# A change to a kernel

A Trainium2 kernel in raw Bass. Each change is traced through the code before it is run; then its result is given, and at the end why.

## The inputs

From the reference program:

~~~python
kernel_name = 'mk_recurrent_d1_jaxref_r8_578c39'
_drawn_inputs = setup_inputs
def setup_inputs(seed: int=0):
    np.random.seed(seed)
    _w = jnp.asarray
    def _L0_attn_setup():
        import jax, jax.numpy as jnp
        import numpy as np
        EMB = 512
        HEADS = 32
        SCALE = 4
        D = EMB // HEADS
        HKV = HEADS // SCALE
        B, S = (2, 256)
        key = jax.random.key(seed)
        ks = jax.random.split(key, 7)
        std = 0.02
        return {'x': jax.random.normal(ks[0], (B, S, EMB), jnp.float32), 'Wq': jax.random.normal(ks[1], (EMB, D, HEADS), jnp.float32) * std, 'bq': jnp.zeros((D, HEADS), jnp.float32), 'Wk': jax.random.normal(ks[2], (EMB, D, HKV), jnp.float32) * std, 'bk': jnp.zeros((D, HKV), jnp.float32), 'Wv': jax.random.normal(ks[3], (EMB, D, HKV), jnp.float32) * std, 'bv': jnp.zeros((D, HKV), jnp.float32)}
    _L0_attn_in = _L0_attn_setup()
    def _L0_ffn_setup():
        import jax, jax.numpy as jnp
        import numpy as np
        RMS_EPS = 1e-05
        key = jax.random.key(seed)
        k1, k2, k3, k4 = jax.random.split(key, 4)
        B, S, H, I = (1, 256, 512, 1792)
        x = jax.random.normal(k1, (B, S, H), dtype=jnp.float32)
        ln_w = jnp.ones((H,), dtype=jnp.float32)
        gate_w = jax.random.normal(k2, (I, H), dtype=jnp.float32) * 0.02
        up_w = jax.random.normal(k3, (I, H), dtype=jnp.float32) * 0.02
        down_w = jax.random.normal(k4, (H, I), dtype=jnp.float32) * 0.02
        return {'x': x, 'ln_w': ln_w, 'gate_w': gate_w, 'up_w': up_w, 'down_w': down_w}
    _L0_ffn_in = _L0_ffn_setup()
    _d = {'L0_attn_x': _L0_attn_in['x'], 'L0_attn_Wq': _L0_attn_in['Wq'], 'L0_attn_bq': _L0_attn_in['bq'], 'L0_attn_Wk': _L0_attn_in['Wk'], 'L0_attn_bk': _L0_attn_in['bk'], 'L0_attn_Wv': _L0_attn_in['Wv'], 'L0_attn_bv': _L0_attn_in['bv'], 'L0_ffn_ln_w': _L0_ffn_in['ln_w'], 'L0_ffn_gate_w': _L0_ffn_in['gate_w'], 'L0_ffn_up_w': _L0_ffn_in['up_w'], 'L0_ffn_down_w': _L0_ffn_in['down_w']}
    _x0 = _d['L0_attn_x']
    _d['L0_attn_x'] = jax.random.normal(jax.random.fold_in(jax.random.key(seed), 1), (1, 2048, 512), dtype=_x0.dtype)
    del _x0
    return _d
def setup_inputs(seed=0):
    import zlib
    import numpy as np
    out = dict(_drawn_inputs(seed))
    spreads = {'L0_attn_bq': (0.0, 0.8),
     'L0_attn_bk': (0.0, 0.8),
     'L0_attn_bv': (0.0, 0.8),
     'L0_ffn_ln_w': (1.0, 0.6)}
    factors = {'L0_attn_Wq': 8.0,
     'L0_attn_Wk': 8.0,
     'L0_attn_Wv': 6.936,
     'L0_ffn_gate_w': 7.871,
     'L0_ffn_up_w': 6.824,
     'L0_ffn_down_w': 6.811}
    for name, (base, spread) in spreads.items():
        noise = np.random.default_rng([zlib.crc32(name.encode()), seed]).standard_normal(out[name].shape)
        drawn = base * np.exp(spread * noise) if base else spread * noise
        out[name] = jnp.asarray(drawn.astype(out[name].dtype))
    for name, factor in factors.items():
        out[name] = (out[name] * factor).astype(out[name].dtype)
    return out
~~~

## The kernel

This version passes the check below. Lines that stand in the diff are not repeated here, as marked.

~~~python
from contextlib import ExitStack
import concourse.bass as bass
from concourse import mybir
F32 = mybir.dt.float32
F32R = mybir.dt.float32r
ALU = mybir.AluOpType
ACT = mybir.ActivationFunctionType
X = mybir.AxisListType.X
P = 128
EPS = 1e-5
D = 16
HKV = 8
REP = 4
QKV = 3 * D * HKV
DG = D * HKV
HALF = D // 2
def build(nc, x, wq, bq, wk, bk, wv, bv, lnw, gate, up, down, out):
    T, E = x.shape
    K = E // P
    TILES = T // P
    TB = 512
    J = TB // P
    NB = T // TB
    NI = gate.shape[0]
    PHASES = 2
    S = NI // PHASES
    LAST = PHASES * NB - 1
# ... lines 28 to 36 stand in the diff
        def ps(name, shape):
            return ctx.enter_context(nc.psum_tensor(name, shape, F32))
        def sem(name):
            return ctx.enter_context(nc.semaphore(name))
        gate_hi, gate_lo = sb("gate_hi", [P, S, K, P], F32R), sb("gate_lo", [P, S, K, P], F32R)
        up_hi, up_lo = sb("up_hi", [P, S, K, P], F32R), sb("up_lo", [P, S, K, P], F32R)
        down_hi, down_lo = sb("down_hi", [P, S, E], F32R), sb("down_lo", [P, S, E], F32R)
        wqkv_hi, wqkv_lo = sb("wqkv_hi", [P, K, QKV], F32R), sb("wqkv_lo", [P, K, QKV], F32R)
        raw = sb("raw", [P, RAW * 3, E])
        fin = raw[:, 0:J, :]
        z = sb("z", [P, J, E])
        zT_raw = sb("zT_raw", [P, K, TB])
        zT_hi, zT_lo = sb("zT_hi", [P, K, TB], F32R), sb("zT_lo", [P, K, TB], F32R)
        h = sb("h", [P, 2, TB])
        h_hi, h_lo = sb("h_hi", [P, 2, TB], F32R), sb("h_lo", [P, 2, TB], F32R)
        y_part = sb("y_part", [P, TILES * E])
        attn = sb("attn", [P, TILES * DG])
        qkv = sb("qkv", [P, A, QKV])
        prod = sb("prod", [P, HALF * DG])
        scores = sb("scores", [P, A, D * D])
        row_max, row_sum = sb("row_max", [P, A, D]), sb("row_sum", [P, A, D])
        row_inv = sb("row_inv", [P, A, D])
        bias = sb("bias", [P, QKV])
# ... lines 60 to 73 stand in the diff
        gate_ps = ps("gate_ps", [P, TB])
        up_ps = ps("up_ps", [P, 2, TB])
        y_ps = ps("y_ps", [P, J, E])
        aux_ps = ps("aux_ps", [P, 512])
        x_first = [sem(f"x_first{j}") for j in range(J)]
# ... lines 79 to 105 stand in the diff
            for j in range(J):
                sp.dma_start(z[:, j, :], x_blocks[0, :, j, :]).then_inc(x_first[j], 16)
            def load_step(step, r):
                for n, w in enumerate((gate, up, down)):
# ... lines 110 to 117 stand in the diff
            def load_fin_x(n):
                wait(sp, w_lo_done, 3 * NI) if isinstance(n, int) else sp.wait_ge(fin_stored, 16 * J * n)
                src = x_blocks[bass.ds(n, 1)].rearrange("a p j e -> (a p) j e")
                sp.dma_start(fin, src).then_inc(fin_x_loaded, 16)
            def store(n):
                dst = out_tiles[bass.ds(n, 1)].rearrange("a p j e -> (a p) j e")
                for j in range(J):
                    sp.wait_ge(fin_done, J * n + j + 1)
                    sp.dma_start(dst[:, j, :], fin[:, j, :]).then_inc(fin_stored, 16)
            load_fin_x(0)
            store(0)
            with sp.Fori(1, NB) as n:
                load_fin_x(n)
                store(n)
            sp.wait_ge(fin_stored, 16 * TILES)
        @block.gpsimd
# ... lines 134 to 174 stand in the diff
                for n, (lhsT, rhs) in enumerate(pairs):
                    last = pe.matmul(acc, lhsT, rhs, start=start and n == 0,
                                     stop=stop and n == len(pairs) - 1)
                return last
            def expand(w_hi, w_lo, step, blk, first_step):
                pairs = []
                for k in range(K):
                    pairs += [(w_hi[:, step, k, :], zT_hi[:, k, :]), (w_hi[:, step, k, :], zT_lo[:, k, :]),
                              (w_lo[:, step, k, :], zT_hi[:, k, :])]
                return pairs
            def gate_product(blk, phase, i):
                pe.wait_ge(w_lo_done, 3 * (S * phase + i) + 1)
                wait(pe, silu_done, S * blk + i)
# ... lines 188 to 213 stand in the diff
                pairs = []
                for k in range(K):
                    pairs += [(zT_hi[:, k, t], wqkv_hi[:, k, :]), (zT_hi[:, k, t], wqkv_lo[:, k, :]),
                              (zT_lo[:, k, t], wqkv_hi[:, k, :])]
                product(aux_ps[:, 0:QKV], pairs, True, True).then_inc(qkv_done, 1)
            def transpose_tile(dst, blk, j):
                pe.wait_ge(z_done, J * blk + j + 1)
                for k in range(K):
                    last = pe.transpose(dst[:, k * P:(k + 1) * P], z[:, j, k * P:(k + 1) * P], ident[:])
# ... lines 223 to 249 stand in the diff
            with pe.Fori(NB, LAST) as blk:
                one_block(blk, 1)
            one_block(LAST, 1, last=True)
# ... lines 253 to 292 stand in the diff
                    if first and i + 1 < S:
                        weights_hi(phase, i + 1)
                    wait(act, h_lo_done, slot_free(blk, i))
                    act.wait_ge(gate_done, S * blk + i + 1)
                    act.activation(h[:, i % 2, :], gate_ps[:], ACT.Silu).then_inc(silu_done, 1)
# ... lines 298 to 336 stand in the diff
                one_block(blk, 1, before=1)
            one_block(LAST, 1, last=True, before=1)
# ... lines 339 to 358 stand in the diff
                        dve.wait_ge(x_first[j], 16)
                    elif j == 0:
# ... lines 361 to 371 stand in the diff
            def zT_lo_chunk(blk, k):
# ... lines 373 to 382 stand in the diff
                def step(instruction):
                    count[0] = count[0] + 1
                    instruction.then_inc(attn_step, 1)
                    dve.wait_ge(attn_step, count[0])
                return step
            def attn_scores(blk, a):
                step = attn_chain(blk, 6 * a)
                dve.wait_ge(qkv_in_sbuf, A * blk + a + 1)
                q = qkv[:, a, 0:DG].rearrange("p (d g) -> p d g", g=HKV)
                k = qkv[:, a, DG:2 * DG].rearrange("p (e g) -> p e g", g=HKV)
                pr = prod[:].rearrange("p (d e g) -> p d e g", e=D, g=HKV)
                s = scores[:, a, :].rearrange("p (d e) -> p d e", e=D)
                for d in (0, HALF):
                    step(dve.tensor_tensor(pr, q[:, d:d + HALF, :].unsqueeze(2).to_broadcast([P, HALF, D, HKV]),
# ... lines 397 to 406 stand in the diff
                e = scores[:, a, :].rearrange("p (d e) -> p d e", e=D)
                v = qkv[:, a, 2 * DG:].rearrange("p (g e) -> p g e", e=D)
                pr = prod[:].rearrange("p (d g e) -> p d g e", g=HKV, e=D)
                o = attn[:, bass.ds(tile * DG, DG)].rearrange("p (d g) -> p d g", g=HKV)
                for d in (0, HALF):
                    step(dve.tensor_tensor(pr, e[:, d:d + HALF, :].unsqueeze(2).to_broadcast([P, HALF, HKV, D]),
                                           v.unsqueeze(1).to_broadcast([P, HALF, HKV, D]), ALU.mult))
                    step(dve.tensor_reduce(o[:, d:d + HALF, :], pr, X, ALU.add))
# ... lines 415 to 423 stand in the diff
                n = blk - 1 - NB
                tile = J * n + j
                y = y_part[:, bass.ds(tile * E, E)]
                s = attn[:, bass.ds(tile * DG, DG)].unsqueeze(2).to_broadcast([P, DG, REP])
                y3 = y.rearrange("p (s r) -> p s r", r=REP)
                dve.wait_ge(y_gate_done, tile + 1)
                dve.tensor_tensor(y3, y3, s, ALU.mult).then_inc(gated_done, 1)
                if j == 0:
# ... lines 432 to 437 stand in the diff
                for i in range(S):
                    if first and i + 1 < S:
                        weights_lo(phase, i + 1)
                    dve.wait_ge(silu_done, S * blk + i + 1)
                    dve.wait_ge(up_done, S * blk + i + 1)
                    dve.tensor_tensor(h[:, i % 2, :], h[:, i % 2, :], up_ps[:, i % 2, :], ALU.mult)\
                       .then_inc(h_done, 1)
                    dve.wait_ge(h_hi_done, S * blk + i + 1)
# ... lines 446 to 490 stand in the diff
            weights_lo(1, 0)
            one_block(NB, 1, first=True)
# ... lines 493 to 501 stand in the diff
    import concourse.bacc as bacc
    from concourse.bass_utils import run_bass_kernel_spmd
    _, T, E = L0_attn_x.shape
    I = L0_ffn_gate_w.shape[0]
    def expand(w):
        return np.asarray(w).reshape(I // P, P, E // P, P).transpose(0, 3, 2, 1).reshape(I // P, P, E)
    arrays = {
        "x": np.asarray(L0_attn_x).reshape(T, E),
        "wq": np.asarray(L0_attn_Wq).reshape(E, -1),
        "bq": np.asarray(L0_attn_bq).reshape(-1),
        "wk": np.asarray(L0_attn_Wk).reshape(E, -1),
        "bk": np.asarray(L0_attn_bk).reshape(-1),
        "wv": np.asarray(L0_attn_Wv).transpose(0, 2, 1).reshape(E, -1),
        "bv": np.asarray(L0_attn_bv).T.reshape(-1),
        "lnw": np.asarray(L0_ffn_ln_w).reshape(E // P, P).T,
        "gate": expand(L0_ffn_gate_w),
        "up": expand(L0_ffn_up_w),
        "down": np.asarray(L0_ffn_down_w).T.reshape(I // P, P, E),
    }
    arrays = {name: np.ascontiguousarray(a) for name, a in arrays.items()}
    nc = bacc.Bacc("TRN2", target_bir_lowering=False, num_devices=1)
    args = [nc.dram_tensor(name, a.shape, mybir.dt.from_np(a.dtype), kind="ExternalInput").ap()
            for name, a in arrays.items()]
    out = nc.dram_tensor("out", (T, E), F32, kind="ExternalOutput").ap()
    build(nc, *args, out)
    r = run_bass_kernel_spmd(nc, [arrays], core_ids=[0])
    return np.asarray(r.results[0]["out"]).reshape(1, T, E)
~~~

## The check

Each version is built for the chip and then run in the instruction-level simulator with its race detector on. The run must end, and the outputs must be finite and agree with the reference within bounds. A version can fail by a data race, a semaphore race, a deadlock, NaN or inf, wrong values, a read of memory that it has not written, or a refusal by the build. The simulator fills memory that was never written with NaN and refuses most reads of bytes that still belong to an earlier tile.

## Change 1, to the kernel above

~~~diff
--- before.py
+++ after.py
@@ -28,9 +28,12 @@
     A = J // PHASES
     RAW = 2
     ATT = 13 * A
-    TRANSPOSE_STEP = 3
+    QKV_STEP = 1
+    TRANSPOSE_STEP = QKV_STEP + A
+    assert J == K and TRANSPOSE_STEP + J - 1 == S - 1
     x_blocks = x.rearrange("(b j p) e -> b p j e", j=J, p=P)
     out_tiles = out.rearrange("(b j p) e -> b p j e", j=J, p=P)
+    zT_kept = nc.dram_tensor("zT_kept", [NB - 1, P, K * TB], F32).ap()
     with ExitStack() as ctx:
         def sb(name, shape, dt=F32):
             return ctx.enter_context(nc.sbuf_tensor(name, shape, dt))
@@ -60,14 +63,14 @@
         lnw_sb = sb("lnw_sb", [P, K])
         ident = sb("ident", [P, P])
         half = sb("half", [P, J])
-        eps = sb("eps", [P, J])
         minus_half = sb("minus_half", [P, J])
-        scratch = sb("scratch", [P, 2])
+        scratch = sb("scratch", [P, 3])
         stats = sb("stats", [P, J, 6])
         mean_var = sb("mean_var", [P, J, 2])
-        tmp = sb("tmp", [P, 3, J])
+        z_var, x_var = sb("z_var", [P, J]), sb("x_var", [P, J])
+        z_std, x_rstd = sb("z_std", [P, J]), sb("x_rstd", [P, J])
         z_scale = sb("z_scale", [P, J])
-        rms = sb("rms", [P, J])
+        rms = sb("rms", [P, TILES])
         wq_raw = y_part[:, 0:K * E].rearrange("p (k n) -> p k n", k=K)
         wqkv_raw = y_part[:, K * E:K * (E + QKV)].rearrange("p (k n) -> p k n", k=K)
         bq_raw = y_part[:, 8 * E:9 * E]
@@ -79,27 +82,33 @@
         x_loaded = sem("x_loaded")
         raw_loaded = [sem(f"raw_loaded{n}") for n in range(3 * RAW)]
         lnw_loaded, qkv_w_loaded, bias_loaded = sem("lnw_loaded"), sem("qkv_w_loaded"), sem("bias_loaded")
+        zT_stored, zT_loaded = sem("zT_stored"), sem("zT_loaded")
         fin_x_loaded, fin_stored = sem("fin_x_loaded"), sem("fin_stored")
         gate_done, up_done, down_done = sem("gate_done"), sem("up_done"), sem("down_done")
         qkv_done, transposed = sem("qkv_done"), sem("transposed")
         silu_done, h_hi_done = sem("silu_done"), sem("h_hi_done")
         zT_raw_done, zT_hi_done = sem("zT_raw_done"), sem("zT_hi_done")
-        w_hi_done, wqkv_hi_done = sem("w_hi_done"), sem("wqkv_hi_done")
+        w_scaled, w_hi_done, wqkv_hi_done = sem("w_scaled"), sem("w_hi_done"), sem("wqkv_hi_done")
+        table_loaded = sem("table_loaded")
         exp_done, y_gate_done = sem("exp_done"), sem("y_gate_done")
         h_done, h_lo_done, zT_lo_done = sem("h_done"), sem("h_lo_done"), sem("zT_lo_done")
         w_lo_done, wqkv_summed, wqkv_lo_done = sem("w_lo_done"), sem("wqkv_summed"), sem("wqkv_lo_done")
         bias_summed, qkv_in_sbuf = sem("bias_summed"), sem("qkv_in_sbuf")
         bn_done, stats_done, z_done = sem("bn_done"), sem("stats_done"), sem("z_done")
-        attn_step, scores_done = sem("attn_step"), sem("scores_done")
+        var_done, attn_step = sem("var_done"), sem("attn_step")
         gated_done, fin_done = sem("gated_done"), sem("fin_done")
         y_free = sem("y_free")
-        ident_zero, const_done, pool_step, scales_done = (
-            sem("ident_zero"), sem("const_done"), sem("pool_step"), sem("scales_done"))
+        ident_zero, const_done, pool_step = sem("ident_zero"), sem("const_done"), sem("pool_step")
+        z_scale_done, rms_done = sem("z_scale_done"), sem("rms_done")
         def wait(eng, s, value):
             if not isinstance(value, int) or value > 0:
                 eng.wait_ge(s, value)
         def slot_free(blk, i):
             return S * blk + i - 1 + (i == 0)
+        def y_whole(blk, j):
+            if isinstance(blk, int) and blk == LAST:
+                return J * (S * blk + S - 2) + (2 * J if j == J - 1 else J + j)
+            return J * (S * blk + S - 1) + j + 1
         block = ctx.enter_context(nc.Block())
         @block.sync
         def _(sp):
@@ -110,8 +119,11 @@
                     wait(sp, w_lo_done, 3 * (step - RAW) + n + 1)
                     src = w[bass.ds(step, 1)].rearrange("a p n -> (a p) n")
                     sp.dma_start(raw[:, 3 * r + n, :], src).then_inc(raw_loaded[3 * r + n], 16)
-            for r in range(RAW):
-                load_step(r, r)
+            load_step(0, 0)
+            sp.dma_start(wq_raw, wq.rearrange("(k p) n -> p k n", p=P)).then_inc(qkv_w_loaded, 16)
+            sp.dma_start(wqkv_raw[:, :, DG:2 * DG], wk.rearrange("(k p) n -> p k n", p=P)).then_inc(qkv_w_loaded, 16)
+            sp.dma_start(wqkv_raw[:, :, 2 * DG:], wv.rearrange("(k p) n -> p k n", p=P)).then_inc(qkv_w_loaded, 16)
+            load_step(1, 1)
             with sp.Fori(1, NI // RAW) as turn:
                 for r in range(RAW):
                     load_step(RAW * turn + r, r)
@@ -134,41 +146,42 @@
         def _(pool):
             pool.memset(ident[:], 0.0).then_inc(ident_zero, 1)
             pool.memset(half[:], 0.5).then_inc(const_done, 1)
-            pool.memset(eps[:], EPS).then_inc(const_done, 1)
             pool.memset(minus_half[:], -0.5).then_inc(const_done, 1)
             pool.wait_ge(ident_zero, 1)
             pool.affine_select(out=ident[:], in_=ident[:], compare_op=ALU.not_equal, fill=1.0, base=0,
                                pattern=[[-1, P]], channel_multiplier=1).then_inc(const_done, 1)
-            pool.wait_ge(const_done, 4)
-            def scales(blk):
-                STEPS = 7
-                var = mean_var[:, :, 1]
-                rstd, ms, r2 = tmp[:, 0, :], tmp[:, 1, :], tmp[:, 2, :]
-                count = [STEPS * blk]
-                def step(instruction):
-                    count[0] = count[0] + 1
-                    instruction.then_inc(pool_step, 1)
-                    pool.wait_ge(pool_step, count[0])
-                pool.wait_ge(stats_done, J * (blk + 1))
-                step(pool.tensor_tensor(ms, var, eps[:], ALU.add))
-                step(pool.tensor_tensor(rstd, ms, minus_half[:], ALU.pow))
-                step(pool.tensor_tensor(ms, var, rstd, ALU.mult))
-                step(pool.tensor_tensor(ms, ms, rstd, ALU.mult))
-                step(pool.tensor_tensor(ms, ms, eps[:], ALU.add))
-                step(pool.tensor_tensor(r2, ms, minus_half[:], ALU.pow))
-                step(pool.tensor_tensor(rms[:], ms, half[:], ALU.pow))
-                pool.tensor_tensor(z_scale[:], rstd, r2, ALU.mult).then_inc(scales_done, 1)
-            def next_block(blk, source):
+            pool.wait_ge(const_done, 3)
+            def scales(blk, source):
+                pool.wait_ge(var_done, 2 * (blk + 1))
+                pool.tensor_tensor(z_scale[:], z_var[:], minus_half[:], ALU.pow).then_inc(z_scale_done, 1)
+                pool.tensor_tensor(x_rstd[:], x_var[:], minus_half[:], ALU.pow).then_inc(pool_step, 1)
+                pool.tensor_tensor(z_std[:], z_var[:], half[:], ALU.pow).then_inc(pool_step, 1)
+                pool.wait_ge(pool_step, 2 * (blk + 1))
+                pool.tensor_tensor(rms[:, bass.ds(source * J, J)], x_rstd[:], z_std[:], ALU.mult)\
+                    .then_inc(rms_done, 1)
+            def next_x(blk, source):
                 pool.wait_ge(transposed, J * (blk + 1))
                 src = x_blocks[bass.ds(source, 1)].rearrange("a p j e -> (a p) j e")
                 pool.dma_start(z[:], src).then_inc(x_loaded, 16)
-                scales(blk + 1)
-            scales(0)
-            with pool.Fori(0, NB - 1) as blk:
-                next_block(blk, blk + 1)
-            next_block(NB - 1, 0)
+            def keep_zT(blk):
+                pool.wait_ge(zT_raw_done, J * blk)
+                dst = zT_kept[bass.ds(blk - 1, 1)].rearrange("a p n -> (a p) n")
+                pool.dma_start(dst, zT_raw[:].rearrange("p k t -> p (k t)")).then_inc(zT_stored, 16)
+            scales(0, 0)
+            next_x(0, 1)
+            scales(1, 1)
+            with pool.Fori(1, NB - 1) as blk:
+                next_x(blk, blk + 1)
+                keep_zT(blk)
+                scales(blk + 1, blk + 1)
+            next_x(NB - 1, 0)
+            keep_zT(NB - 1)
+            scales(NB, 0)
+            pool.wait_ge(zT_stored, 16 * (NB - 1))
             with pool.Fori(NB, LAST) as blk:
-                next_block(blk, blk - (NB - 1))
+                pool.wait_ge(zT_lo_done, K * (blk + 1))
+                src = zT_kept[bass.ds(blk - NB, 1)].rearrange("a p n -> (a p) n")
+                pool.dma_start(zT_raw[:].rearrange("p k t -> p (k t)"), src).then_inc(zT_loaded, 16)
         @block.tensor
         def _(pe):
             def product(acc, pairs, start, stop):
@@ -188,26 +201,32 @@
                 pairs = expand(gate_hi, gate_lo, i, blk, i == 0)
                 for k in range(K):
                     if i == 0:
-                        pe.wait_ge(zT_hi_done, K * blk + k + 1)
-                        pe.wait_ge(zT_lo_done, K * blk + k + 1)
+                        ready = K * blk + k + 1 if not isinstance(blk, int) or blk else K
+                        pe.wait_ge(zT_hi_done, ready)
+                        pe.wait_ge(zT_lo_done, ready)
                     last = product(gate_ps[:], pairs[3 * k:3 * k + 3], k == 0, k == K - 1)
                 last.then_inc(gate_done, 1)
             def up_product(blk, phase, i):
                 pe.wait_ge(w_lo_done, 3 * (S * phase + i) + 2)
                 wait(pe, h_done, slot_free(blk, i))
                 product(up_ps[:, i % 2, :], expand(up_hi, up_lo, i, blk, False), True, True).then_inc(up_done, 1)
-            def down_product(blk, phase, i):
+            def down_wait(blk, phase, i):
                 pe.wait_ge(w_lo_done, 3 * (S * phase + i) + 3)
                 pe.wait_ge(h_lo_done, S * blk + i + 1)
                 if i == 0:
                     wait(pe, y_free, J * blk)
+            def down_tile(i, j):
+                t = slice(j * P, (j + 1) * P)
+                pairs = [(h_hi[:, i % 2, t], down_hi[:, i, :]), (h_hi[:, i % 2, t], down_lo[:, i, :]),
+                         (h_lo[:, i % 2, t], down_hi[:, i, :])]
+                product(y_ps[:, j, :], pairs, i == 0, i == S - 1).then_inc(down_done, 1)
+            def down_product(blk, phase, i):
+                down_wait(blk, phase, i)
                 for j in range(J):
-                    t = slice(j * P, (j + 1) * P)
-                    pairs = [(h_hi[:, i % 2, t], down_hi[:, i, :]), (h_hi[:, i % 2, t], down_lo[:, i, :]),
-                             (h_lo[:, i % 2, t], down_hi[:, i, :])]
-                    last = product(y_ps[:, j, :], pairs, i == 0, i == S - 1)
-                last.then_inc(down_done, 1)
+                    down_tile(i, j)
             def qkv_product(blk, phase, a):
+                if isinstance(blk, int) and blk == 0 and a == 0:
+                    pe.wait_ge(wqkv_lo_done, 1)
                 if a:
                     pe.wait_ge(qkv_in_sbuf, A * blk + a)
                 t = slice((A * phase + a) * P, (A * phase + a + 1) * P)
@@ -223,27 +242,36 @@
                 last.then_inc(transposed, 1)
             def transpose_next(blk, j):
                 if j:
-                    pe.wait_ge(zT_raw_done, J * (blk + 1) + j)
+                    pe.wait_ge(zT_raw_done, J * blk + j)
                 else:
                     pe.wait_ge(qkv_in_sbuf, A * (blk + 1))
                 transpose_tile(aux_ps, blk + 1, j)
             def one_block(blk, phase, last=False):
                 for i in range(S):
                     gate_product(blk, phase, i)
-                    if i == S - 1 and not last:
+                    if i == S - 1 and phase == 0:
                         transpose_next(blk, J - 1)
                     up_product(blk, phase, i)
-                    if i < A:
-                        qkv_product(blk, phase, i)
-                    if TRANSPOSE_STEP <= i < S - 1 and not last:
+                    if QKV_STEP <= i < TRANSPOSE_STEP:
+                        qkv_product(blk, phase, i - QKV_STEP)
+                    if TRANSPOSE_STEP <= i < S - 1 and phase == 0:
                         transpose_next(blk, i - TRANSPOSE_STEP)
-                    if i:
+                    if i and not (last and i == S - 1):
                         down_product(blk, phase, i - 1)
-                down_product(blk, phase, S - 1)
-            pe.wait_ge(const_done, 4)
+                if not last:
+                    down_product(blk, phase, S - 1)
+                else:
+                    down_wait(blk, phase, S - 2)
+                    for j in range(J - 1):
+                        down_tile(S - 2, j)
+                    down_wait(blk, phase, S - 1)
+                    for j in range(J - 1):
+                        down_tile(S - 1, j)
+                    down_tile(S - 2, J - 1)
+                    down_tile(S - 1, J - 1)
+            pe.wait_ge(const_done, 3)
             for j in range(J):
                 transpose_tile(y_ps[:, j, :], 0, j)
-            pe.wait_ge(wqkv_lo_done, 1)
             one_block(0, 0)
             with pe.Fori(1, NB) as blk:
                 one_block(blk, 0)
@@ -253,40 +281,41 @@
         @block.scalar
         def _(act):
             act.dma_start(lnw_sb[:], lnw).then_inc(lnw_loaded, 16)
-            act.dma_start(wq_raw, wq.rearrange("(k p) n -> p k n", p=P)).then_inc(qkv_w_loaded, 16)
-            act.dma_start(wqkv_raw[:, :, DG:2 * DG], wk.rearrange("(k p) n -> p k n", p=P)).then_inc(qkv_w_loaded, 16)
-            act.dma_start(wqkv_raw[:, :, 2 * DG:], wv.rearrange("(k p) n -> p k n", p=P)).then_inc(qkv_w_loaded, 16)
             act.dma_start(bq_raw, bq.partition_broadcast(P)).then_inc(bias_loaded, 16)
             act.dma_start(bias[:, DG:2 * DG], bk.partition_broadcast(P)).then_inc(bias_loaded, 16)
             act.dma_start(bias[:, 2 * DG:], bv.partition_broadcast(P)).then_inc(bias_loaded, 16)
-            def weights_hi(phase, i):
+            def weights_hi(phase, i, pieces=range(3)):
                 step = S * phase + i
-                for n, w_hi in enumerate((gate_hi, up_hi, down_hi)):
+                for n in pieces:
                     slot = 3 * (step % RAW) + n
                     act.wait_ge(raw_loaded[slot], 16 * (step // RAW + 1))
                     if n < 2:
                         for k in range(K):
-                            last = act.activation(w_hi[:, i, k, :], raw[:, slot, k * P:(k + 1) * P], ACT.Copy,
-                                                  scale=lnw_sb[:, k:k + 1])
+                            part = raw[:, slot, k * P:(k + 1) * P]
+                            last = act.activation(part, part, ACT.Copy, scale=lnw_sb[:, k:k + 1])
+                        last.then_inc(w_scaled, 1)
+                        act.wait_ge(w_scaled, 2 * step + n + 1)
+                        w_hi = (gate_hi, up_hi)[n][:, i, :, :].rearrange("p k n -> p (k n)")
                     else:
-                        last = act.activation(w_hi[:, i, :], raw[:, slot, :], ACT.Copy)
-                    last.then_inc(w_hi_done, 1)
-            def zT_raw_tile(src, blk, j):
+                        w_hi = down_hi[:, i, :]
+                    act.activation(w_hi, raw[:, slot, :], ACT.Copy).then_inc(w_hi_done, 1)
+            def zT_raw_tile(blk, j):
                 act.wait_ge(transposed, J * blk + j + 1)
                 if j == 0:
-                    wait(act, zT_lo_done, K * blk)
-                act.activation(zT_raw[:, :, j * P:(j + 1) * P], src.rearrange("p (k t) -> p k t", k=K),
+                    act.wait_ge(zT_lo_done, K * blk)
+                    wait(act, zT_stored, 16 * (blk - 1))
+                act.activation(zT_raw[:, :, j * P:(j + 1) * P], aux_ps[:].rearrange("p (k t) -> p k t", k=K),
                                ACT.Copy).then_inc(zT_raw_done, 1)
             def zT_hi_chunk(k):
                 act.activation(zT_hi[:, k, :], zT_raw[:, k, :], ACT.Copy).then_inc(zT_hi_done, 1)
             def h_hi_part(blk, i):
                 act.wait_ge(h_done, S * blk + i + 1)
-                wait(act, down_done, slot_free(blk, i))
+                wait(act, down_done, J * slot_free(blk, i))
                 act.activation(h_hi[:, i % 2, :], h[:, i % 2, :], ACT.Copy).then_inc(h_hi_done, 1)
             def one_block(blk, phase, first=False, last=False, before=None):
                 if before == 0:
-                    act.wait_ge(down_done, S * blk)
                     for j in range(J):
+                        act.wait_ge(down_done, y_whole(blk - 1, j))
                         act.activation(y_part[:, bass.ds((J * blk - J + j) * E, E)], y_ps[:, j, :],
                                        ACT.Copy).then_inc(y_free, 1)
                 for i in range(S):
@@ -298,39 +327,45 @@
                     if i < S - 1 or last:
                         h_hi_part(blk, i)
                     else:
-                        zT_raw_tile(aux_ps[:], blk + 1, J - 1)
+                        if phase == 0:
+                            zT_raw_tile(blk + 1, J - 1)
+                            act.wait_ge(zT_raw_done, J * (blk + 1))
+                        else:
+                            act.wait_ge(zT_loaded, 16 * (blk + 1 - NB))
                         act.wait_ge(up_done, S * (blk + 1))
-                        act.wait_ge(zT_raw_done, J * (blk + 2))
                         zT_hi_chunk(0)
                         h_hi_part(blk, i)
                         for k in range(1, K):
                             zT_hi_chunk(k)
+                    if i == 0 and before is None:
+                        act.wait_ge(wqkv_summed, 1)
+                        act.wait_ge(qkv_w_loaded, 48)
+                        act.activation(wqkv_hi[:], wqkv_raw, ACT.Copy).then_inc(wqkv_hi_done, 1)
                     if i == 0 and before == 1:
                         y_gate(blk)
-                    if TRANSPOSE_STEP <= i < S - 1 and not last:
-                        zT_raw_tile(aux_ps[:], blk + 1, i - TRANSPOSE_STEP)
-                    if i == 3:
-                        act.wait_ge(scores_done, blk + 1)
+                    if TRANSPOSE_STEP <= i < S - 1 and phase == 0:
+                        zT_raw_tile(blk + 1, i - TRANSPOSE_STEP)
+                    if i == 4:
+                        act.wait_ge(attn_step, ATT * blk + 6 * A)
                         act.activation(scores[:], scores[:], ACT.Exp, scale=float(D) ** -0.5).then_inc(exp_done, 1)
             def y_gate(blk):
                 for j in range(J):
                     act.wait_ge(y_free, J * (blk - 1) + j + 1)
                     y = y_part[:, bass.ds((J * (blk - 1 - NB) + j) * E, E)]
                     act.activation(y, y, ACT.Silu).then_inc(y_gate_done, 1)
+            act.wait_ge(table_loaded, 1)
+            act.activation(scratch[:, 1:2], scratch[:, 0:1], ACT.Silu).then_inc(table_loaded, 1)
             act.wait_ge(lnw_loaded, 16)
-            weights_hi(0, 0)
+            weights_hi(0, 0, (0, 1))
             for j in range(J):
-                zT_raw_tile(y_ps[:, j, :], 0, j)
-            act.wait_ge(zT_raw_done, J)
-            for k in range(K):
-                zT_hi_chunk(k)
-            act.wait_ge(wqkv_summed, 1)
-            act.wait_ge(qkv_w_loaded, 48)
-            act.activation(wqkv_hi[:], wqkv_raw, ACT.Copy).then_inc(wqkv_hi_done, 1)
+                act.wait_ge(transposed, j + 1)
+                act.activation(zT_hi[:, :, j * P:(j + 1) * P], y_ps[:, j, :].rearrange("p (k t) -> p k t", k=K),
+                               ACT.Copy).then_inc(zT_hi_done, 1)
+            weights_hi(0, 0, (2,))
             one_block(0, 0, first=True)
             with act.Fori(1, NB) as blk:
                 one_block(blk, 0, before=0)
-            act.wait_ge(down_done, S * (NB - 1) + 1)
+            act.wait_ge(down_done, J * (S * (NB - 1) + 1))
             weights_hi(1, 0)
             one_block(NB, 1, first=True, before=0)
             with act.Fori(NB + 1, LAST) as blk:
@@ -339,20 +374,17 @@
             y_gate(LAST + 1)
         @block.vector
         def _(dve):
-            def weights_lo(phase, i):
+            def weights_lo(phase, i, pieces=range(3)):
                 step = S * phase + i
-                for n, (w_hi, w_lo) in enumerate(((gate_hi, gate_lo), (up_hi, up_lo), (down_hi, down_lo))):
+                for n in pieces:
                     slot = 3 * (step % RAW) + n
+                    w_hi, w_lo = ((gate_hi, gate_lo), (up_hi, up_lo), (down_hi, down_lo))[n]
+                    w_hi, w_lo = w_hi[:, i], w_lo[:, i]
+                    if n < 2:
+                        w_hi, w_lo = w_hi.rearrange("p k n -> p (k n)"), w_lo.rearrange("p k n -> p (k n)")
                     dve.wait_ge(w_hi_done, 3 * step + n + 1)
-                    if n < 2:
-                        for k in range(K):
-                            last = dve.scalar_tensor_tensor(
-                                w_lo[:, i, k, :], raw[:, slot, k * P:(k + 1) * P], lnw_sb[:, k:k + 1],
-                                w_hi[:, i, k, :].bitcast(F32), ALU.mult, ALU.subtract)
-                    else:
-                        last = dve.tensor_tensor(w_lo[:, i, :], raw[:, slot, :], w_hi[:, i, :].bitcast(F32),
-                                                 ALU.subtract)
-                    last.then_inc(w_lo_done, 1)
+                    dve.tensor_tensor(w_lo, raw[:, slot, :], w_hi.bitcast(F32), ALU.subtract)\
+                        .then_inc(w_lo_done, 1)
             def statistics(blk):
                 for j in range(J):
                     if isinstance(blk, int) and blk == 0:
@@ -361,11 +393,16 @@
                         dve.wait_ge(x_loaded, 16 * blk)
                     dve.bn_stats(stats[:, j, :], z[:, j, :]).then_inc(bn_done, 1)
                 dve.wait_ge(bn_done, J * (blk + 1))
-                dve.memset(scratch[:, 0:1], 0.0)
+                dve.memset(scratch[:, 2:3], 0.0)
                 for j in range(J):
                     dve.bn_aggr(mean_var[:, j, :], stats[:, j, :]).then_inc(stats_done, 1)
+                wait(dve, rms_done, blk)
+                dve.wait_ge(stats_done, J * (blk + 1))
+                dve.tensor_scalar(z_var[:], mean_var[:, :, 1], 1.0 + EPS, EPS * EPS, ALU.mult, ALU.add)\
+                    .then_inc(var_done, 1)
+                dve.tensor_scalar(x_var[:], mean_var[:, :, 1], EPS, None, ALU.add).then_inc(var_done, 1)
             def normalise(blk):
-                dve.wait_ge(scales_done, blk + 1)
+                dve.wait_ge(z_scale_done, blk + 1)
                 for j in range(J):
                     dve.tensor_scalar(z[:, j, :], z[:, j, :], mean_var[:, j, 0:1], z_scale[:, j:j + 1],
                                       ALU.subtract, ALU.mult).then_inc(z_done, 1)
@@ -373,10 +410,9 @@
                 dve.wait_ge(zT_hi_done, K * blk + k + 1)
                 dve.tensor_tensor(zT_lo[:, k, :], zT_raw[:, k, :], zT_hi[:, k, :].bitcast(F32),
                                   ALU.subtract).then_inc(zT_lo_done, 1)
-            def qkv_out(blk, phase, a):
+            def qkv_out(blk, tile, a):
                 dve.wait_ge(qkv_done, A * blk + a + 1)
-                j = A * phase + a
-                dve.scalar_tensor_tensor(qkv[:, a, :], aux_ps[:, 0:QKV], rms[:, j:j + 1], bias[:],
+                dve.scalar_tensor_tensor(qkv[:, a, :], aux_ps[:, 0:QKV], rms[:, bass.ds(tile, 1)], bias[:],
                                          ALU.mult, ALU.add).then_inc(qkv_in_sbuf, 1)
             def attn_chain(blk, start):
                 count = [ATT * blk + start]
@@ -397,10 +433,7 @@
                                            k.unsqueeze(1).to_broadcast([P, HALF, D, HKV]), ALU.mult))
                     step(dve.tensor_reduce(s[:, d:d + HALF, :], pr, X, ALU.add))
                 step(dve.tensor_reduce(row_max[:, a, :], s, X, ALU.max))
-                less = dve.tensor_tensor(s, s, row_max[:, a, :].unsqueeze(2).to_broadcast([P, D, D]), ALU.subtract)
-                step(less)
-                if a == A - 1:
-                    dve.memset(scratch[:, 1:2], 0.0).then_inc(scores_done, 1)
+                step(dve.tensor_tensor(s, s, row_max[:, a, :].unsqueeze(2).to_broadcast([P, D, D]), ALU.subtract))
             def attn_values(blk, tile, a):
                 step = attn_chain(blk, 6 * A + 7 * a)
                 dve.wait_ge(exp_done, blk + 1)
@@ -415,9 +448,9 @@
                 step(dve.tensor_reduce(row_sum[:, a, :], e, X, ALU.add))
                 step(dve.reciprocal(row_inv[:, a, :], row_sum[:, a, :]))
                 step(dve.tensor_tensor(o, o, row_inv[:, a, :].unsqueeze(2).to_broadcast([P, D, HKV]), ALU.mult))
-            def y_sum(blk):
-                dve.wait_ge(down_done, S * blk)
-                for j in range(J):
+            def y_sum(blk, tiles=range(J)):
+                for j in tiles:
+                    dve.wait_ge(down_done, y_whole(blk - 1, j))
                     y = y_part[:, bass.ds((J * (blk - 1 - NB) + j) * E, E)]
                     dve.tensor_tensor(y, y_ps[:, j, :], y, ALU.add).then_inc(y_free, 1)
             def finish(blk, j):
@@ -432,6 +465,17 @@
                     dve.wait_ge(fin_x_loaded, 16 * (n + 1))
                 dve.wait_ge(gated_done, tile + 1)
                 dve.tensor_tensor(fin[:, j, :], y, fin[:, j, :], ALU.add).then_inc(fin_done, 1)
+            def qkv_weights_lo():
+                dve.wait_ge(qkv_w_loaded, 48)
+                dve.tensor_reduce(wqkv_raw[:, :, 0:DG], wq_raw.rearrange("p k (n r) -> p k n r", r=REP), X,
+                                  ALU.add).then_inc(wqkv_summed, 1)
+                dve.wait_ge(bias_loaded, 48)
+                dve.tensor_reduce(bias[:, 0:DG], bq_raw.rearrange("p (n r) -> p n r", r=REP), X,
+                                  ALU.add).then_inc(bias_summed, 1)
+                dve.wait_ge(wqkv_hi_done, 1)
+                dve.tensor_tensor(wqkv_lo[:], wqkv_raw, wqkv_hi[:].bitcast(F32), ALU.subtract)\
+                   .then_inc(wqkv_lo_done, 1)
+                dve.wait_ge(bias_summed, 1)
             def one_block(blk, phase, first=False, last=False, before=None):
                 if before == 1:
                     y_sum(blk)
@@ -446,45 +490,40 @@
                     dve.tensor_tensor(h_lo[:, i % 2, :], h[:, i % 2, :], h_hi[:, i % 2, :].bitcast(F32),
                                       ALU.subtract).then_inc(h_lo_done, 1)
                     tile = J * (blk - NB * phase) + A * phase
-                    if i == 0:
-                        qkv_out(blk, phase, 0)
+                    if i == 0 and before is None and phase == 0 and first:
+                        qkv_weights_lo()
+                    if i == 0 and phase == 0:
+                        statistics(blk + 1)
+                    if i == 1:
+                        if phase == 0 or first:
+                            dve.wait_ge(rms_done, blk + 1)
+                        qkv_out(blk, tile, 0)
                         attn_scores(blk, 0)
-                    if i == 1:
-                        qkv_out(blk, phase, 1)
-                        if not last:
-                            statistics(blk + 1)
-                        if before == 1:
-                            finish(blk, 0)
                     if i == 2:
-                        if not last:
+                        qkv_out(blk, tile + 1, 1)
+                        if phase == 0:
                             normalise(blk + 1)
+                    if i in (2, 4) and before == 1:
+                        finish(blk, i - 2)
+                        finish(blk, i - 1)
+                    if i == 3:
                         attn_scores(blk, 1)
-                    if i == 3 and before == 1:
-                        for j in range(1, J):
-                            finish(blk, j)
-                    if i == 4:
+                    if i == 5:
                         attn_values(blk, tile, 0)
-                    if i == 5:
-                        attn_values(blk, tile + 1, 1)
                 if not last:
                     for k in range(K):
                         zT_lo_chunk(blk + 1, k)
+                attn_values(blk, tile + 1, 1)
+            dve.memset(scratch[:, 0:1], 0.0).then_inc(table_loaded, 1)
             statistics(0)
-            dve.wait_ge(lnw_loaded, 16)
-            weights_lo(0, 0)
             normalise(0)
-            dve.wait_ge(qkv_w_loaded, 48)
-            dve.tensor_reduce(wqkv_raw[:, :, 0:DG], wq_raw.rearrange("p k (n r) -> p k n r", r=REP), X,
-                              ALU.add).then_inc(wqkv_summed, 1)
-            dve.wait_ge(bias_loaded, 48)
-            dve.tensor_reduce(bias[:, 0:DG], bq_raw.rearrange("p (n r) -> p n r", r=REP), X,
-                              ALU.add).then_inc(bias_summed, 1)
-            for k in range(K):
-                zT_lo_chunk(0, k)
-            dve.wait_ge(wqkv_hi_done, 1)
-            dve.tensor_tensor(wqkv_lo[:], wqkv_raw, wqkv_hi[:].bitcast(F32), ALU.subtract)\
-               .then_inc(wqkv_lo_done, 1)
-            dve.wait_ge(bias_summed, 1)
+            weights_lo(0, 0, (0,))
+            for j in range(J):
+                dve.wait_ge(zT_hi_done, j + 1)
+                t = slice(j * P, (j + 1) * P)
+                dve.tensor_tensor(zT_lo[:, :, t], y_ps[:, j, :].rearrange("p (k t) -> p k t", k=K),
+                                  zT_hi[:, :, t].bitcast(F32), ALU.subtract).then_inc(zT_lo_done, 1)
+            weights_lo(0, 0, (1, 2))
             one_block(0, 0, first=True)
             with dve.Fori(1, NB) as blk:
                 one_block(blk, 0)
@@ -493,9 +532,11 @@
             with dve.Fori(NB + 1, LAST) as blk:
                 one_block(blk, 1, before=1)
             one_block(LAST, 1, last=True, before=1)
-            y_sum(LAST + 1)
+            y_sum(LAST + 1, (0, 1))
             for j in range(J):
                 finish(LAST + 1, j)
+                if j + 2 < J:
+                    y_sum(LAST + 1, (j + 2,))
 def kernel(L0_attn_x, L0_attn_Wq, L0_attn_bq, L0_attn_Wk, L0_attn_bk, L0_attn_Wv, L0_attn_bv,
            L0_ffn_ln_w, L0_ffn_gate_w, L0_ffn_up_w, L0_ffn_down_w):
     import numpy as np
~~~

### Trace

1. Hunks in order. NI=14, S=7, NB=4, LAST=7, J=K=4, A=2, ATT=26, TILES=16.
- Constants: QKV_STEP=1, TRANSPOSE_STEP=3; the assert gives 3+4-1=6=S-1. New DRAM `zT_kept` [3,128,2048].
- SBUF: `eps` and `tmp` go; `z_var`, `x_var`, `z_std`, `x_rstd` come; `rms` becomes [P,16], `scratch` [P,3].
- Semaphores: `zT_stored`, `zT_loaded`, `w_scaled`, `table_loaded`, `var_done`, `z_scale_done`, `rms_done`; helper `y_whole`.
- SP: issues the wq/wk/wv loads into `y_part`.
- Pool: new `scales`; `next_x` split off; `keep_zT`; phase 1 reloads `zT_raw`.
- PE: per-tile `down_done`, qkv at steps 1 and 2, transposes only in phase 0, reordered tail in the last block.
- ACT: `raw` scaled in place, first `zT_hi` straight from `y_ps`, exp at step 4, table preload.
- DVE: one subtraction per weight, variance ops, attention moved, `qkv_weights_lo` in block 0, tail interleaved.

2. Space, in bytes per partition. Six weight tensors 86016, wqkv 12288, raw 12288, z 8192, zT 24576, h 12288, y_part 32768, attn 8192, qkv 3072, prod 4096, scores 2048, rows 384, bias 1536, lnw 16, ident 512, half pair 32: 208304. The rest is scratch 12, stats 96, mean_var 32, four vectors 64, z_scale 16, rms 64: 208588. The SBUF page of the Trainium skill leaves about 208 KiB. Slack 4404, growth 52. PSUM is unchanged at 1+2+4+1=8 banks.

3. Do the new scales compute the same values? Old: v+e, v/(v+e)+e, rsqrt product. That product is rsqrt(v(1+e)+e²), which is `z_var` to the -0.5. The old rms is sqrt(v(1+e)+e²)/sqrt(v+e), which is `z_std * x_rstd`. Equal.

4. Scale buffers. `statistics(blk)` waits `rms_done` blk before rewriting `z_var`/`x_var`; at 0 it is skipped with no earlier reader. Pool's `z_scale` read is not in `pool_step`, but DVE waits `z_scale_done` in `normalise` before the next statistics. Pool waits its two other results through `pool_step` 2*(blk+1). `rms` 0..3 is rewritten by `scales(4,0)`; block 4 reads columns 2 and 3 after `rms_done` 5, since `first` is true. Later blocks read columns written earlier, behind that wait in program order. Writers precede readers.

5. Start-up. PE transposes into four banks of `y_ps`; ACT reads bank j after `transposed` j+1; DVE reads it after `zT_hi_done` j+1. Could ACT and DVE meet in one bank? ACT is then at j+1, so no. Could down 0 overwrite an unread bank, as `y_free` 0 is skipped? Block 0's gate waits `ready`=K=4 on `zT_lo_done`, the last DVE read. Closed.

6. `zT_raw_done` no longer counts block 0, so block b completes at 4b. `transpose_next(blk,j)` waits 4*blk+j: j=1 in block 0 waits 1, right. `keep_zT(1)` waits 4 and stores slot 0. ACT's first write for block 2 waits `zT_lo_done` 8 and `zT_stored` 16; for block 4 it waits 48. Pool reaches `keep_zT(3)` once `transposed` is 16, at the end of block 2, so there is no cycle. Each store ends before the next is issued, so the count is never filled by two in flight.

7. Reload. Pool waits `zT_stored` 48 before any DRAM read. At blk=4 it waits `zT_lo_done` 20 (4 initial, then blocks 1..4), loads slot 0, which is block 1, for block 5. ACT waits `zT_loaded` 16*(5-4)=16. At blk=6: 28, slot 2, block 3, ACT waits 48. The DMA page demands the full count; these are full counts. DVE reads `zT_raw` behind `zT_hi_done`.

8. `aux_ps`. In phase 0, transposes begin at step 3 after `qkv_in_sbuf` A*(blk+1). The next block's qkv 0 follows gate 0, which waits `zT_hi_done`, made after ACT waited for its last `zT_raw` tile. In phase 1, could qkv 0 of block 5 overwrite block 4's qkv 1 before DVE reads it? DVE waits `qkv_in_sbuf` in `attn_scores` at step 3, then raises later `h_lo_done` counts that PE waits for. Ordered.

9. Weights. `w_scaled` rises twice per step; the wait 2*step+n+1 is 1, 2, then 3, 4. The hi copy reads `raw` behind it. DVE waits `w_hi_done` 3*step+n+1, and SP reloads only after `w_lo_done` of that slot. `fin` aliases raw after `w_lo_done` 42. Phase 1 step 0 waits `down_done` 4*22=88, down 0 of block 3; the block-4 copies of `y_ps` cover the rest before step 1.

10. Is qkv weight preparation a cycle? ACT at block 0 step 0 gives `h_hi_done` 1, then waits `wqkv_summed`. DVE gives `h_lo_done`, waits 48 from SP, sums, and waits `wqkv_hi_done`. PE waits `wqkv_lo_done` only at step 1, after gate 1 and up 1. No cycle. `y_part` is first overwritten in block 1 behind `down_done`, which follows the PE wait on `wqkv_lo_done`.

11. Down counts. `h_hi_part` waits 4*slot_free: step 2 of block 0 waits 4, down 0. In block 7, downs 0..4 end at 216; tiles 0..2 of step 5 give 219, of step 6 220, 221, 222, then tile 3 gives 223, 224. `y_whole(7,j)` returns 220, 221, 222, 224. Other blocks: 4*(7blk+6)+j+1, the tile's last product. `h_hi_part(6)` in block 7 waits 216, reached before the deferred downs. PE writes only other banks while a finished one is read.

12. Attention. Scores take 6 steps each, values 7 each: 0-6, 6-12, 12-19, 19-26. ACT waits ATT*blk+12 before exp at step 4; DVE produces it at step 3 and waits `exp_done` at step 5. `attn_values` 1 ends the block before `finish` in the next reads that tile.

13. Tail. `y_sum` 0,1; finish 0; `y_sum` 2; finish 1; `y_sum` 3; finish 2, 3. ACT's `y_gate(8)` waits `y_free` 29..32, in the same order. Completes. `table_loaded`: ACT's own increment follows its wait for 1, so only DVE's memset meets it.

14. Operands. `rms[:, bass.ds(tile, 1)]` is a pointer scalar at a register-held offset. The Trainium skill does not say whether that form builds; fp32 alignment holds. `zT_kept` omits `kind`, also unstated. Pool touches only SBUF and DRAM, and DVE has one PSUM input per instruction.

15. No fault follows from the printed lines. The riskiest new access is Pool's overwrite of `zT_raw` in phase 1, closed by `pool.wait_ge(zT_lo_done, K * (blk + 1))` with ACT's `zT_loaded` wait. The register-held pointer scalar remains the residual doubt. The forecast is a pass.

Verdict before the run: it passes the check (chance of passing: 80 in 100).

### Result

The version passed the check.

## Why change 1 passed

A near version failed with a data race:

~~~text
RaceCondition: Single-core race (core 0)
WRITE(scratch) without proper synchronization with prior op WRITE(scratch) which is Activation instruction #5, but this WRITE is only synchronized with Activation instructions through #0.
Prior Instruction I-1742 : ACT Activation wait:S[table_loaded]>=1 out=[dt.float32@scratch_set+1:[[2, 128], [1, 1]]] in=[dt.float32@scratch_set:[[2, 128], [1, 1]], 0, 1, 0] func=ActivationFunctionType.Silu  update:S[table_loaded]++1
Current Instruction I-2489 : DVE Memset wait:S[bn_done]>=4 out=[dt.float32@scratch_set+1:[[2, 128], [1, 1]]] mode=Const constant=0 
~~~

From that version to this one:

~~~diff
--- before.py
+++ after.py
@@ -65,5 +65,5 @@
         half = sb("half", [P, J])
         minus_half = sb("minus_half", [P, J])
-        scratch = sb("scratch", [P, 2])
+        scratch = sb("scratch", [P, 3])
         stats = sb("stats", [P, J, 6])
         mean_var = sb("mean_var", [P, J, 2])
@@ -394,5 +394,5 @@
                     dve.bn_stats(stats[:, j, :], z[:, j, :]).then_inc(bn_done, 1)
                 dve.wait_ge(bn_done, J * (blk + 1))
-                dve.memset(scratch[:, 1:2], 0.0)
+                dve.memset(scratch[:, 2:3], 0.0)
                 for j in range(J):
                     dve.bn_aggr(mean_var[:, j, :], stats[:, j, :]).then_inc(stats_done, 1)
@@ -496,5 +496,5 @@
                         statistics(blk + 1)
                     if i == 1:
-                        if phase == 0:
+                        if phase == 0 or first:
                             dve.wait_ge(rms_done, blk + 1)
                         qkv_out(blk, tile, 0)
~~~

The easiest place to break was the dead `scratch` tile, which two engines write. ACT writes column 1 with `act.activation(scratch[:, 1:2], scratch[:, 0:1], ACT.Silu)`; DVE writes column 0 before ACT, ordered by `table_loaded`, and then writes a filler column in `statistics`. Here the filler is `dve.memset(scratch[:, 2:3], 0.0)`, with `scratch` widened to [P, 3], so no byte has two unordered writers.

The near version kept [P, 2] and `scratch[:, 1:2]`. The message names that pair: the ACT Silu and the DVE Memset, both on `scratch_set+1`. The memset waits only `bn_done`, which DVE itself raises, and DVE never waits for ACT's increment of `table_loaded`. The rule comes from the message: two writes to the same bytes by different engines need an order, even when nobody reads the value.

The other differing line is `if phase == 0 or first:`. It makes block NB wait for `rms_done` before `qkv_out` reads `rms` columns 2 and 3, which `scales(NB, 0)` rewrites. Without it nothing printed orders that read against Pool's write of the same columns; that is likely a second race, but the near run stopped at the first and does not show it.

On a chip. No chip run of this version is shown, and a pass in the simulator leaves that open.

The trace in hindsight. The forecast was right. No single step decided it; steps 4 to 13 close the real dependencies, and step 4 closes the `rms` read through `first`. The scratch pair was missed: step 1 lists "`scratch` [P,3]" and step 13 treats `table_loaded` only as a semaphore, never asking who else writes column 1. Step 9 holds on a recount: S * (NB - 1) + 1 is 7*3+1=22, so 88 is right, and the "block-4 copies of `y_ps`", which are of block 3's sums and made in block 4, wait for all of block 3's downs before `weights_hi(1, 1)`. The result settles step 14's doubts: the pointer scalar at a register-held offset and `zT_kept` without `kind` both build.

To carry over. When a change adds a dummy instruction that writes a scratch tile, list every engine that writes each column and find the wait between them, since an unread value still races.
